# A change to a kernel

A Trainium2 kernel in raw Bass. Each change is traced through the code before it is run; then its result is given, and at the end why.

## The inputs

From the reference program:

~~~python
kernel_name = 'mk_adaln_ffn_d1_seqx_r2_61f93a'
_drawn_inputs = setup_inputs
def setup_inputs(seed: int=0):
    np.random.seed(seed)
    _w = jnp.asarray
    def _rec_inputs():
        import jax
        import jax.numpy as jnp
        _rk = jax.random.key(seed)
        x = -7.109e-05 + 0.9999 * jax.random.normal(jax.random.fold_in(_rk, 1), (8, 512, 2048), jnp.float32)
        _lenS = 512 - jax.random.randint(jax.random.fold_in(_rk, 7), (8,), 0, max(1, 512 // 4) + 1, jnp.int32)
        _lenS2 = 512 - jax.random.randint(jax.random.fold_in(_rk, 8), (8,), 0, max(1, 512 // 4) + 1, jnp.int32)
        itok_B_4_50 = jax.random.randint(jax.random.fold_in(_rk, 11), (8,), 4, 51, jnp.int32)
        return (x, itok_B_4_50)
    x, itok_B_4_50 = _rec_inputs()
    def _L0_cond_setup():
        import jax, jax.numpy as jnp
        import numpy as np
        RANK = 16
        ALPHA = 16.0
        SCALING = ALPHA / RANK
        key = jax.random.key(seed)
        k1, k2, k3, k4 = jax.random.split(key, 4)
        batch, n_tok, d_in, d_out, n_adapters, rank = (8, 1024, 2048, 2048, 64, RANK)
        x = jax.random.normal(k1, (batch, n_tok, d_in), dtype=jnp.float32)
        A = jax.random.normal(k2, (n_adapters, d_out, rank), dtype=jnp.float32) * 0.02
        B = jax.random.normal(k3, (n_adapters, rank, d_in), dtype=jnp.float32)
        adapter_ids = jax.random.randint(k4, (batch,), 0, n_adapters, dtype=jnp.int32)
        return {'x': x, 'A': A, 'B': B, 'adapter_ids': adapter_ids}
    _L0_cond_all = _L0_cond_setup()
    _L0_cond_in = {k: v for k, v in _L0_cond_all.items() if k in ('A', 'B')}
    del _L0_cond_all
    def _L0_ffn_setup():
        import jax, jax.numpy as jnp
        import numpy as np
        BATCH, TOK, DIM, OUT = (4, 1024, 2048, 2048)
        E, R, TOP_K = (8, 16, 2)
        SCALING = 16.0 / R
        key = jax.random.key(seed)
        ks = jax.random.split(key, 6)
        return {'x': jax.random.normal(ks[0], (BATCH, TOK, DIM), dtype=jnp.float32), 'W_base': jax.random.normal(ks[1], (OUT, DIM), dtype=jnp.float32) / np.sqrt(DIM), 'b_base': jax.random.normal(ks[2], (OUT,), dtype=jnp.float32) * 0.01, 'W_gate': jax.random.normal(ks[3], (E, DIM), dtype=jnp.float32) * 0.01, 'A': jax.random.normal(ks[4], (E, R, DIM), dtype=jnp.float32) / np.sqrt(DIM), 'B': jax.random.normal(ks[5], (OUT, OUT // OUT * R * 0 + R), dtype=jnp.float32)[None].repeat(E, 0) * 0.0 + jax.random.normal(ks[5], (E, OUT, R), dtype=jnp.float32) * 0.02}
    _L0_ffn_all = _L0_ffn_setup()
    _L0_ffn_in = {k: v for k, v in _L0_ffn_all.items() if k in ('W_base', 'b_base', 'W_gate', 'A', 'B')}
    del _L0_ffn_all
    return {'x': x, 'itok_B_4_50': itok_B_4_50, 'L0_cond_A': _L0_cond_in['A'], 'L0_cond_B': _L0_cond_in['B'], 'L0_ffn_W_base': _L0_ffn_in['W_base'], 'L0_ffn_b_base': _L0_ffn_in['b_base'], 'L0_ffn_W_gate': _L0_ffn_in['W_gate'], 'L0_ffn_A': _L0_ffn_in['A'], 'L0_ffn_B': _L0_ffn_in['B']}
def setup_inputs(seed=0):
    import zlib
    import numpy as np
    out = dict(_drawn_inputs(seed))
    spreads = {}
    factors = {'L0_ffn_b_base': 8.0}
    for name, (base, spread) in spreads.items():
        noise = np.random.default_rng([zlib.crc32(name.encode()), seed]).standard_normal(out[name].shape)
        drawn = base * np.exp(spread * noise) if base else spread * noise
        out[name] = jnp.asarray(drawn.astype(out[name].dtype))
    for name, factor in factors.items():
        out[name] = (out[name] * factor).astype(out[name].dtype)
    return out
~~~

## The kernel

This version passes the check below.

~~~python
from contextlib import ExitStack
import concourse.bass as bass
from concourse import mybir
F32 = mybir.dt.float32
BF16 = mybir.dt.bfloat16
I32 = mybir.dt.int32
ALU = mybir.AluOpType
ACT = mybir.ActivationFunctionType
AX_X = mybir.AxisListType.X
P = 128
BATCH, TOK, DIM = 8, 512, 2048
RANK = 16
EXPERTS = 8
CH = DIM // P
QUARTERS = 4
QW = DIM // QUARTERS
QC = CH // QUARTERS
SLOTS = 4
ROUNDS = BATCH // SLOTS
STRIPS = 4
SUB = TOK // P
OUT_BANKS = 4
PARTS = 3
HOLD = RANK + EXPERTS
def adaln_ffn_kernel(nc, xT, ids, A, B, WT, bias, WgT, AeT, BeT, fold, spread, block8, rank_desc, ident, out):
    with ExitStack() as ctx:
        def sb(name, shape, dt):
            return ctx.enter_context(nc.sbuf_tensor(name, shape, dt))
        def ps(name, shape):
            return ctx.enter_context(nc.psum_tensor(name, shape, F32))
        def sem(name):
            return ctx.enter_context(nc.semaphore(name))
        x_sb = sb("x_sb", [P, SLOTS, CH, TOK], F32)
        w_ring = x_sb[:, SLOTS - 1, :, :].rearrange("p (s c) n -> p s c n", s=QUARTERS)
        aeT_sb = x_sb[:, SLOTS - 2, 0:QC, :].rearrange("p c n -> p (c n)").rearrange(
            "p (c n) -> p c n", c=CH)
        early = x_sb[:, SLOTS - 2, QC:3 * QC, :].rearrange("p c n -> p (c n)")
        a_raw = early[:, 0:DIM].rearrange("p (b c r) -> p b c r", b=BATCH, c=CH)
        own_sb = early[:, DIM:DIM + BATCH * P].rearrange("p (b k r) -> p b k r", b=BATCH, r=RANK)
        a_m1 = sb("a_m1", [P, DIM], F32)
        a_sb = a_m1[:, :].rearrange("p (c b r) -> p c b r", c=CH, b=BATCH)
        a_cols = a_m1[:, :].rearrange("p (c k) -> p c k", c=CH)
        m0_sb = sb("m0_sb", [P, DIM], F32)
        m_sb = [m0_sb, a_m1]
        b_raw = sb("b_raw", [P, SLOTS, CH, RANK], F32)
        b_sb = sb("b_sb", [P, SLOTS, CH, 2, RANK], F32)
        be_sb = sb("be_sb", [P, DIM], F32)
        wg_sb = sb("wg_sb", [P, CH, EXPERTS], F32)
        bias_sb = sb("bias_sb", [P, CH], F32)
        ids_sb = sb("ids_sb", [1, BATCH], I32)
        g_parts = sb("g_parts", [P, PARTS, DIM], BF16)
        g_rest = sb("g_rest", [P, 2, QW], F32)
        g_stack = sb("g_stack", [PARTS * RANK, 2, DIM], BF16)
        lg_sb = sb("lg_sb", [P, HOLD], F32)
        head_sb = sb("head_sb", [P, BATCH, HOLD], F32)
        h_sb = sb("h_sb", [P, BATCH, RANK], F32)
        hd_sb = sb("hd_sb", [P, 2, EXPERTS, RANK], F32)
        fold_sb = sb("fold_sb", [PARTS * RANK, P], BF16)
        block8_sb = sb("block8_sb", [P, EXPERTS, RANK], F32)
        desc_sb = sb("desc_sb", [P, SUB, EXPERTS], F32)
        ident_sb = sb("ident_sb", [P, P], F32)
        bx_sb = sb("bx_sb", [P, TOK], F32)
        hold_sb = sb("hold_sb", [P, SUB, HOLD], F32)
        z_sb = sb("z_sb", [P, SUB, EXPERTS, RANK], F32)
        zt_sb = sb("zt_sb", [P, 2, TOK], F32)
        e_a = sb("e_a", [P, SUB, EXPERTS], F32)
        e_b = sb("e_b", [P, SUB, EXPERTS], F32)
        e_c = sb("e_c", [P, SUB, EXPERTS], F32)
        e_d = sb("e_d", [P, SUB, EXPERTS], F32)
        col = sb("col", [P, 8, SUB], F32)
        out_ps = [ps(f"out_ps{i}", [P, TOK]) for i in range(OUT_BANKS)]
        m_ps = [ps(f"m_ps{i}", [P, QW]) for i in range(2)]
        bx_ps = ps("bx_ps", [P, TOK])
        tok_ps = ps("tok_ps", [P, TOK])
        hold_ps = tok_ps[:, 0:SUB * HOLD].rearrange("p (s h) -> p s h", s=SUB)
        head_ps = tok_ps[:, 0:BATCH * HOLD].rearrange("p (b h) -> p b h", b=BATCH)
        ids_loaded = sem("ids_loaded")
        a_loaded = sem("a_loaded")
        be_loaded = sem("be_loaded")
        ae_loaded = sem("ae_loaded")
        consts_loaded = sem("consts_loaded")
        b_loaded = [sem(f"b_loaded{i}") for i in range(SLOTS)]
        a_packed = sem("a_packed")
        own_ready = sem("own_ready")
        b_ready = sem("b_ready")
        w_loaded = [sem(f"w_loaded{i}") for i in range(QUARTERS)]
        w_used = sem("w_used")
        x_loaded = [sem(f"x_loaded{i}") for i in range(SLOTS)]
        x_stored = [sem(f"x_stored{i}") for i in range(SLOTS)]
        h_done = sem("h_done")
        lg_done = sem("lg_done")
        head_done = sem("head_done")
        ps_read = sem("ps_read")
        g_part1 = sem("g_part1")
        g_part2 = sem("g_part2")
        g_part3 = sem("g_part3")
        g_stacked = [sem(f"g_stacked{i}") for i in range(2)]
        hd_ready = sem("hd_ready")
        bx_done = sem("bx_done")
        bx_ready = sem("bx_ready")
        hold_done = sem("hold_done")
        step = sem("step")
        shifted = sem("shifted")
        exp_ready = sem("exp_ready")
        route_ready = sem("route_ready")
        z_ready = sem("z_ready")
        zt_done = sem("zt_done")
        zt_ready = sem("zt_ready")
        m_done = sem("m_done")
        m_ready = sem("m_ready")
        out_done = sem("out_done")
        out_ready = sem("out_ready")
        N_CONSTS = 7
        block = ctx.enter_context(nc.Block())
        @block.sync
        def _(sp):
            sp.dma_start(ids_sb[:, :], ids).then_inc(ids_loaded, 16)
            sp.wait_ge(ids_loaded, 16)
            which = [sp.value_load(ids_sb[0:1, b:b + 1], min_val=0, max_val=A.shape[0] - 1) for b in range(BATCH)]
            for b in range(BATCH):
                sp.dma_start(a_raw[:, b:b + 1, :, :], A[bass.ds(which[b], 1)].rearrange("a p c r -> p a c r")).then_inc(a_loaded, 16)
            sp.dma_start(aeT_sb, AeT).then_inc(ae_loaded, 16)
            def load_w(q, s):
                sp.dma_start(w_ring[:, s, :, :], WT[q, s]).then_inc(w_loaded[s], 16)
            def load_x(b, s):
                sp.dma_start(b_raw[:, s:s + 1, :, :], B[bass.ds(which[b], 1)].rearrange("a p c r -> p a c r")).then_inc(b_loaded[s], 16)
                for q in range(QUARTERS):
                    sp.dma_start(x_sb[:, s, q * QC:(q + 1) * QC, :], xT[b, q]).then_inc(x_loaded[s], 16)
            for s in range(QUARTERS):
                load_w(0, s)
            with sp.Fori(1, QUARTERS) as q:
                for s in range(QUARTERS):
                    sp.wait_ge(w_used, q * QUARTERS + (s + 1 - QUARTERS))
                    sp.dma_start(w_ring[:, s, :, :], WT[bass.ds(q, 1), s].rearrange("a p c n -> p (a c) n")).then_inc(w_loaded[s], 16)
            sp.dma_start(be_sb[:, :], BeT).then_inc(be_loaded, 16)
            load_x(0, 0)
            load_x(1, 1)
            sp.wait_ge(head_done, 1)
            load_x(2, 2)
            sp.wait_ge(w_used, QUARTERS * QUARTERS)
            load_x(3, 3)
            def store(b, s):
                for q in range(QUARTERS):
                    sp.wait_ge(out_ready, b * CH + (q + 1) * QC)
                    sp.dma_start(out[b, q], x_sb[:, s, q * QC:(q + 1) * QC, :]).then_inc(x_stored[s], 16)
            for s in range(SLOTS):
                store(s, s)
                if s > 0:
                    sp.wait_ge(x_stored[s - 1], 16 * QUARTERS)
                    load_x(SLOTS + s - 1, s - 1)
            sp.wait_ge(x_stored[SLOTS - 1], 16 * QUARTERS)
            load_x(BATCH - 1, SLOTS - 1)
            for s in range(SLOTS):
                store(SLOTS + s, s)
            for s in range(SLOTS):
                sp.wait_ge(x_stored[s], ROUNDS * 16 * QUARTERS)
        @block.gpsimd
        def _(pool):
            def double_b(b):
                pool.wait_ge(b_loaded[b % SLOTS], 16 * (b // SLOTS + 1))
                if b >= SLOTS:
                    pool.wait_ge(bx_done, b - SLOTS + 1)
                pool.tensor_copy(b_sb[:, b % SLOTS, :, :, :],
                                 b_raw[:, b % SLOTS, :, :].unsqueeze(2).to_broadcast([P, CH, 2, RANK])).then_inc(b_ready, 1)
            for b in range(SLOTS):
                double_b(b)
            pool.wait_ge(g_part3, QUARTERS)
            for b in range(BATCH):
                if b >= 2:
                    pool.wait_ge(m_done, (b - 1) * QUARTERS)
                for k in range(PARTS):
                    pool.dma_start(g_stack[k * RANK:(k + 1) * RANK, b % 2, :],
                                   g_parts[b * RANK:(b + 1) * RANK, k, :]).then_inc(g_stacked[b % 2], 16)
                if 3 <= b < 3 + SLOTS:
                    double_b(b - 3 + SLOTS)
        @block.scalar
        def _(act):
            act.dma_start(wg_sb[:, :, :], WgT).then_inc(consts_loaded, 16)
            act.dma_start(bias_sb[:, :], bias).then_inc(consts_loaded, 16)
            act.dma_start(fold_sb[:, :], fold).then_inc(consts_loaded, 16)
            act.dma_start(block8_sb[:, :, :], block8).then_inc(consts_loaded, 16)
            act.dma_start(desc_sb[:, :, :], rank_desc).then_inc(consts_loaded, 16)
            act.dma_start(ident_sb[:, :], ident).then_inc(consts_loaded, 16)
            act.dma_start(lg_sb[:, 0:RANK], spread).then_inc(consts_loaded, 16)
            act.wait_ge(a_loaded, 16 * BATCH)
            act.activation(a_sb[:, :, BATCH // 2:, :], a_raw[:, BATCH // 2:, :, :].rearrange("p b c r -> p c b r"),
                           ACT.Copy).then_inc(a_packed, 1)
            with act.Fori(0, QUARTERS // 2) as h:
                for j in range(2):
                    act.wait_ge(w_used, h * (2 * QUARTERS) + (j + 1) * QUARTERS)
                    act.activation(g_parts[:, 0, bass.ds(h * (2 * QW) + j * QW, QW)], m_ps[j][:, :], ACT.Copy).then_inc(g_part1, 1)
                    act.wait_ge(ps_read, h * 2 + (j + 4))
                    act.activation(g_parts[:, 1, bass.ds(h * (2 * QW) + j * QW, QW)], g_rest[:, j, :], ACT.Copy).then_inc(g_part2, 1)
            def copy_m(g, s, q):
                act.wait_ge(m_done, g * (SLOTS * QUARTERS) + (s * QUARTERS + q + 1))
                if s >= 2:
                    act.wait_ge(out_done, g * (SLOTS * CH) + (s - 1) * CH)
                act.activation(m_sb[s % 2][:, q * QW:(q + 1) * QW], m_ps[q % 2][:, :], ACT.Copy).then_inc(m_ready, 1)
            with act.Fori(0, ROUNDS) as g:
                for s in range(SLOTS):
                    act.wait_ge(bx_done, g * SLOTS + (s + 1))
                    if s >= 1:
                        act.wait_ge(hold_done, g * SLOTS + s)
                    act.activation(bx_sb[:, :], bx_ps[:, :], ACT.Copy).then_inc(bx_ready, 1)
                    copy_m(g, s, 0)
                    act.wait_ge(shifted, g * SLOTS + (s + 1))
                    act.activation(e_b[:, :, :], e_a[:, :, :], ACT.Exp).then_inc(exp_ready, 1)
                    for q in range(1, QUARTERS):
                        copy_m(g, s, q)
                    act.wait_ge(zt_done, g * SLOTS + (s + 1))
                    act.activation(zt_sb[:, s % 2, :], bx_ps[:, :], ACT.Copy).then_inc(zt_ready, 1)
                act.wait_ge(out_done, g * (SLOTS * CH) + SLOTS * CH)
        @block.vector
        def _(dve):
            dve.wait_ge(consts_loaded, 16 * N_CONSTS)
            dve.tensor_copy(own_sb, ident_sb[:, :].rearrange("p (b r) -> p b r", b=BATCH).unsqueeze(2).to_broadcast(
                [P, BATCH, P // RANK, RANK])).then_inc(own_ready, 1)
            dve.wait_ge(a_loaded, 16 * BATCH)
            dve.tensor_copy(a_sb[:, :, 0:BATCH // 2, :],
                            a_raw[:, 0:BATCH // 2, :, :].rearrange("p b c r -> p c b r")).then_inc(a_packed, 1)
            dve.wait_ge(h_done, 1)
            dve.tensor_copy(h_sb[:, :, :].rearrange("p b r -> p (b r)"), bx_ps[:, 0:P]).then_inc(ps_read, 1)
            dve.wait_ge(lg_done, 1)
            dve.tensor_scalar(lg_sb[:, RANK:HOLD], tok_ps[:, 0:EXPERTS], 0.5, None, ALU.mult).then_inc(ps_read, 1)
            dve.wait_ge(head_done, 1)
            dve.tensor_copy(head_sb[:, :, :], head_ps).then_inc(ps_read, 1)
            with dve.Fori(0, QUARTERS // 2) as h:
                for j in range(2):
                    part = bass.ds(h * (2 * QW) + j * QW, QW)
                    dve.wait_ge(g_part1, h * 2 + (j + 1))
                    dve.tensor_tensor(g_rest[:, j, :], m_ps[j][:, :], g_parts[:, 0, part], ALU.subtract).then_inc(ps_read, 1)
                    dve.wait_ge(g_part2, h * 2 + (j + 1))
                    dve.tensor_tensor(g_parts[:, 2, part], g_rest[:, j, :], g_parts[:, 1, part], ALU.subtract).then_inc(g_part3, 1)
            def wide(c):
                return col[:, c, :].unsqueeze(2).to_broadcast([P, SUB, EXPERTS])
            N_STEPS = 20
            def routing(g, s):
                count = [0]
                def then(ins):
                    count[0] += 1
                    ins.then_inc(step, 1)
                    dve.wait_ge(step, g * (SLOTS * N_STEPS) + (s * N_STEPS + count[0]))
                dve.wait_ge(hold_done, g * SLOTS + (s + 1))
                then(dve.tensor_copy(hold_sb[:, :, :], hold_ps))
                logits = hold_sb[:, :, RANK:HOLD]
                then(dve.tensor_reduce(col[:, 0, :], logits, AX_X, ALU.max))
                dve.tensor_tensor(e_a[:, :, :], logits, wide(0), ALU.subtract).then_inc(shifted, 1)
                dve.wait_ge(exp_ready, g * SLOTS + (s + 1))
                then(dve.tensor_reduce(col[:, 1, :], e_b[:, :, :], AX_X, ALU.add))
                then(dve.reciprocal(col[:, 2, :], col[:, 1, :]))
                then(dve.tensor_tensor(e_a[:, :, :], e_b[:, :, :], wide(2), ALU.mult))
                then(dve.tensor_reduce(col[:, 3, :], e_a[:, :, :], AX_X, ALU.max))
                then(dve.tensor_tensor(e_b[:, :, :], e_a[:, :, :], wide(3), ALU.is_equal))
                then(dve.tensor_tensor(e_c[:, :, :], e_b[:, :, :], desc_sb[:, :, :], ALU.mult))
                then(dve.tensor_reduce(col[:, 4, :], e_c[:, :, :], AX_X, ALU.max))
                then(dve.tensor_tensor(e_b[:, :, :], e_c[:, :, :], wide(4), ALU.is_equal))
                then(dve.scalar_tensor_tensor(out=e_c[:, :, :], in0=e_b[:, :, :], scalar=-2.0, in1=e_a[:, :, :],
                                              op0=ALU.mult, op1=ALU.add))
                then(dve.tensor_reduce(col[:, 5, :], e_c[:, :, :], AX_X, ALU.max))
                then(dve.tensor_tensor(e_d[:, :, :], e_c[:, :, :], wide(5), ALU.is_equal))
                then(dve.tensor_tensor(e_c[:, :, :], e_d[:, :, :], desc_sb[:, :, :], ALU.mult))
                then(dve.tensor_reduce(col[:, 6, :], e_c[:, :, :], AX_X, ALU.max))
                then(dve.tensor_tensor(e_d[:, :, :], e_c[:, :, :], wide(6), ALU.is_equal))
                then(dve.tensor_tensor(e_c[:, :, :], e_b[:, :, :], e_d[:, :, :], ALU.add))
                then(dve.tensor_tensor(e_d[:, :, :], e_a[:, :, :], e_c[:, :, :], ALU.mult))
                then(dve.tensor_reduce(col[:, 7, :], e_d[:, :, :], AX_X, ALU.add))
                then(dve.reciprocal(col[:, 0, :], col[:, 7, :]))
                assert count[0] == N_STEPS
                dve.tensor_tensor(e_a[:, :, :], e_d[:, :, :], wide(0), ALU.mult).then_inc(route_ready, 1)
                dve.wait_ge(route_ready, g * SLOTS + (s + 1))
                if s >= 1:
                    dve.wait_ge(zt_done, g * SLOTS + s)
                for t in range(SUB):
                    z = dve.tensor_tensor(z_sb[:, t, :, :],
                                          hold_sb[:, t, 0:RANK].unsqueeze(1).to_broadcast([P, EXPERTS, RANK]),
                                          e_a[:, t, :].unsqueeze(2).to_broadcast([P, EXPERTS, RANK]), ALU.mult)
                z.then_inc(z_ready, 1)
            def diagonal(g, s):
                if s >= 2:
                    dve.wait_ge(m_done, g * (SLOTS * QUARTERS) + (s - 1) * QUARTERS)
                b_h = h_sb[:, bass.ds(g * SLOTS + s, 1), :]
                dve.tensor_tensor(hd_sb[:, s % 2, :, :], b_h.to_broadcast([P, EXPERTS, RANK]), block8_sb[:, :, :],
                                  ALU.mult).then_inc(hd_ready, 1)
            def finish(g, s, chunks):
                for c in chunks:
                    dve.wait_ge(out_done, g * (SLOTS * CH) + (s * CH + c + 1))
                    dve.scalar_tensor_tensor(out=x_sb[:, s, c, :], in0=out_ps[c % OUT_BANKS][:, :],
                                             scalar=bias_sb[:, c:c + 1], in1=x_sb[:, s, c, :],
                                             op0=ALU.add, op1=ALU.add).then_inc(out_ready, 1)
            with dve.Fori(0, ROUNDS) as g:
                diagonal(g, 0)
                routing(g, 0)
                for s in range(SLOTS):
                    last = s == SLOTS - 1
                    if not last:
                        diagonal(g, s + 1)
                    finish(g, s, range(0, 8))
                    if not last:
                        routing(g, s + 1)
                    finish(g, s, range(8, CH))
        @block.tensor
        def _(pe):
            pe.wait_ge(a_packed, 2)
            pe.wait_ge(ae_loaded, 16)
            for c in range(CH):
                mm = pe.matmul(bx_ps[:, 0:P], aeT_sb[:, c, :], a_cols[:, c, :], start=(c == 0), stop=(c == CH - 1))
            mm.then_inc(h_done, 1)
            pe.wait_ge(consts_loaded, 16 * N_CONSTS)
            for c in range(CH):
                mm = pe.matmul(tok_ps[:, 0:EXPERTS], a_cols[:, c, :], wg_sb[:, c, :], start=(c == 0), stop=(c == CH - 1))
            mm.then_inc(lg_done, 1)
            pe.wait_ge(own_ready, 1)
            pe.wait_ge(ps_read, 2)
            for b in range(BATCH):
                own = own_sb[:, b, :, :].rearrange("p k r -> p (k r)")
                mm = pe.matmul(head_ps[:, b, :], own, lg_sb[:, :], start=True, stop=True)
            mm.then_inc(head_done, 1)
            with pe.Fori(0, QUARTERS // 2) as h:
                for j in range(2):
                    pe.wait_ge(ps_read, h * 2 + (j + 2))
                    for s in range(QUARTERS):
                        pe.wait_ge(w_loaded[s], h * 32 + 16 * (j + 1))
                        for i in range(QC):
                            c = s * QC + i
                            mm = pe.matmul(m_ps[j][:, :], a_cols[:, c, :], w_ring[:, s, i, :],
                                           start=(c == 0), stop=(c == CH - 1))
                        mm.then_inc(w_used, 1)
            def multiply_b(g, s):
                pe.wait_ge(x_loaded[s], g * (16 * QUARTERS) + 16 * QUARTERS)
                pe.wait_ge(b_ready, g * SLOTS + (s + 1))
                if s >= 1:
                    pe.wait_ge(zt_ready, g * SLOTS + s)
                for c in range(CH):
                    j = c % STRIPS
                    own = b_sb[:, s, c, :, :].rearrange("p k r -> p (k r)")
                    mm = pe.matmul(bx_ps[32 * j:32 * (j + 1), :], own, x_sb[:, s, c, :],
                                   start=(c < STRIPS), stop=(c >= CH - STRIPS))
                mm.then_inc(bx_done, 1)
            def multiply_head(g, s):
                pe.wait_ge(bx_ready, g * SLOTS + (s + 1))
                if s >= 1:
                    pe.wait_ge(z_ready, g * SLOTS + s)
                for t in range(SUB):
                    mm = pe.matmul(hold_ps[:, t, :], bx_sb[:, t * P:(t + 1) * P],
                                   head_sb[:, bass.ds(g * SLOTS + s, 1), :].rearrange("p a h -> p (a h)"),
                                   start=True, stop=True)
                mm.then_inc(hold_done, 1)
            def multiply_m(g, s, quarters):
                for q in quarters:
                    if q == 0:
                        pe.wait_ge(hd_ready, g * SLOTS + (s + 1))
                        pe.wait_ge(g_stacked[s % 2], g * (2 * 16 * PARTS) + (s // 2 + 1) * 16 * PARTS)
                    if s * QUARTERS + q >= 2:
                        pe.wait_ge(m_ready, g * (SLOTS * QUARTERS) + (s * QUARTERS + q - 1))
                    part = slice(q * QW, (q + 1) * QW)
                    pe.matmul(m_ps[q % 2][:, :], hd_sb[:, s % 2, :, :].rearrange("p e r -> p (e r)"), be_sb[:, part],
                              start=True, stop=False)
                    pe.matmul(m_ps[q % 2][:, :], fold_sb[:, :], g_stack[:, s % 2, part],
                              start=False, stop=True).then_inc(m_done, 1)
            def turn_z(g, s):
                pe.wait_ge(z_ready, g * SLOTS + (s + 1))
                for t in range(SUB):
                    mm = pe.transpose(bx_ps[:, t * P:(t + 1) * P], z_sb[:, t, :, :].rearrange("p e r -> p (e r)"),
                                      ident_sb[:, :])
                mm.then_inc(zt_done, 1)
            def multiply_out(g, s, chunks):
                for c in chunks:
                    if c == 0:
                        pe.wait_ge(zt_ready, g * SLOTS + (s + 1))
                    if c % QC == 0:
                        pe.wait_ge(m_ready, g * (SLOTS * QUARTERS) + (s * QUARTERS + c // QC + 1))
                    if s * CH + c >= OUT_BANKS:
                        pe.wait_ge(out_ready, g * (SLOTS * CH) + (s * CH + c + 1 - OUT_BANKS))
                    pe.matmul(out_ps[c % OUT_BANKS][:, :], m_sb[s % 2][:, c * P:(c + 1) * P], zt_sb[:, s % 2, :],
                              start=True, stop=True).then_inc(out_done, 1)
            pe.wait_ge(be_loaded, 16)
            pe.wait_ge(ps_read, 3 + QUARTERS)
            with pe.Fori(0, ROUNDS) as g:
                multiply_b(g, 0)
                multiply_head(g, 0)
                multiply_m(g, 0, range(QUARTERS))
                turn_z(g, 0)
                for s in range(SLOTS):
                    nxt = s + 1 < SLOTS
                    multiply_out(g, s, range(0, 4))
                    if nxt:
                        multiply_b(g, s + 1)
                    multiply_out(g, s, range(4, 8))
                    if nxt:
                        multiply_head(g, s + 1)
                        multiply_m(g, s + 1, range(0, 2))
                    multiply_out(g, s, range(8, 12))
                    if nxt:
                        multiply_m(g, s + 1, range(2, 4))
                        turn_z(g, s + 1)
                    multiply_out(g, s, range(12, 16))
                pe.wait_ge(out_ready, g * (SLOTS * CH) + SLOTS * CH)
def kernel(x, itok_B_4_50, L0_cond_A, L0_cond_B, L0_ffn_W_base, L0_ffn_b_base, L0_ffn_W_gate, L0_ffn_A, L0_ffn_B):
    import ml_dtypes
    import numpy as np
    import concourse.bacc as bacc
    from concourse.bass_utils import run_bass_kernel_spmd
    def lay(a):
        return np.ascontiguousarray(a)
    x, W = np.asarray(x), np.asarray(L0_ffn_W_base)
    eye, rank_eye = np.eye(P, dtype=np.float32), np.eye(RANK, dtype=np.float32)
    arrays = {
        "xT": lay(x.reshape(BATCH, TOK, QUARTERS, QC, P).transpose(0, 2, 4, 3, 1)),
        "ids": lay(np.asarray(itok_B_4_50).reshape(1, BATCH)),
        "A": lay(np.asarray(L0_cond_A).reshape(-1, P, CH, RANK)),
        "B": lay(np.asarray(L0_cond_B).reshape(-1, RANK, CH, P).transpose(0, 3, 2, 1)),
        "WT": lay(W.reshape(QUARTERS, QW, P, QUARTERS, QC).transpose(0, 3, 2, 4, 1)),
        "bias": lay(np.asarray(L0_ffn_b_base).reshape(CH, P).T),
        "WgT": lay(np.asarray(L0_ffn_W_gate).reshape(EXPERTS, P, CH).transpose(1, 2, 0)),
        "AeT": lay(np.asarray(L0_ffn_A).reshape(EXPERTS * RANK, P, CH).transpose(1, 2, 0)),
        "BeT": lay(np.asarray(L0_ffn_B).transpose(0, 2, 1).reshape(EXPERTS * RANK, DIM)),
        "fold": lay(np.tile(rank_eye, (PARTS, EXPERTS)).astype(ml_dtypes.bfloat16)),
        "spread": lay(np.tile(rank_eye * 0.5, (BATCH, 1))),
        "block8": lay(np.kron(np.eye(EXPERTS, dtype=np.float32), np.ones((RANK, RANK), np.float32)).reshape(P, EXPERTS, RANK)),
        "rank_desc": lay(np.broadcast_to(np.arange(EXPERTS, 0, -1, dtype=np.float32), (P, SUB, EXPERTS))),
        "ident": eye,
    }
    nc = bacc.Bacc("TRN2", target_bir_lowering=False, num_devices=1)
    args = [nc.dram_tensor(name, a.shape, mybir.dt.from_np(a.dtype), kind="ExternalInput").ap()
            for name, a in arrays.items()]
    out = nc.dram_tensor("out", (BATCH, QUARTERS, P, QC, TOK), F32, kind="ExternalOutput").ap()
    adaln_ffn_kernel(nc, *args, out)
    r = run_bass_kernel_spmd(nc, [arrays], core_ids=[0])
    got = r.results[0]["out"].reshape(BATCH, QUARTERS, P, QC, TOK)
    return lay(got.transpose(0, 4, 1, 3, 2).reshape(BATCH, TOK, DIM))
~~~

## The check

Each version is built for the chip and then run in the instruction-level simulator with its race detector on. The run must end, and the outputs must be finite and agree with the reference within bounds. A version can fail by a data race, a semaphore race, a deadlock, NaN or inf, wrong values, a read of memory that it has not written, or a refusal by the build. The simulator fills memory that was never written with NaN and refuses most reads of bytes that still belong to an earlier tile.

## Change 1, to the kernel above

~~~diff
--- before.py
+++ after.py
@@ -22,6 +22,13 @@
 OUT_BANKS = 4
 PARTS = 3
 HOLD = RANK + EXPERTS
+HALF = P // 2
+HX = EXPERTS // 2
+PAIRS = QUARTERS // 2
+A_STEPS = 2
+G_STEPS = A_STEPS + QUARTERS
+def place(b):
+    return 2 * (b % SLOTS) + b // SLOTS
 def adaln_ffn_kernel(nc, xT, ids, A, B, WT, bias, WgT, AeT, BeT, fold, spread, block8, rank_desc, ident, out):
     with ExitStack() as ctx:
         def sb(name, shape, dt):
@@ -50,12 +57,13 @@
         ids_sb = sb("ids_sb", [1, BATCH], I32)
         g_parts = sb("g_parts", [P, PARTS, DIM], BF16)
         g_rest = sb("g_rest", [P, 2, QW], F32)
-        g_stack = sb("g_stack", [PARTS * RANK, 2, DIM], BF16)
+        g_swap = sb("g_swap", [P, PARTS, DIM], BF16)
         lg_sb = sb("lg_sb", [P, HOLD], F32)
         head_sb = sb("head_sb", [P, BATCH, HOLD], F32)
         h_sb = sb("h_sb", [P, BATCH, RANK], F32)
         hd_sb = sb("hd_sb", [P, 2, EXPERTS, RANK], F32)
-        fold_sb = sb("fold_sb", [PARTS * RANK, P], BF16)
+        fold_sb = sb("fold_sb", [P, HX, HX * RANK], BF16)
+        fold_cur = sb("fold_cur", [P, 2, HX * RANK], BF16)
         block8_sb = sb("block8_sb", [P, EXPERTS, RANK], F32)
         desc_sb = sb("desc_sb", [P, SUB, EXPERTS], F32)
         ident_sb = sb("ident_sb", [P, P], F32)
@@ -79,6 +87,7 @@
         be_loaded = sem("be_loaded")
         ae_loaded = sem("ae_loaded")
         consts_loaded = sem("consts_loaded")
+        ident_loaded = sem("ident_loaded")
         b_loaded = [sem(f"b_loaded{i}") for i in range(SLOTS)]
         a_packed = sem("a_packed")
         own_ready = sem("own_ready")
@@ -90,11 +99,12 @@
         h_done = sem("h_done")
         lg_done = sem("lg_done")
         head_done = sem("head_done")
-        ps_read = sem("ps_read")
+        dve_early = sem("dve_early")
         g_part1 = sem("g_part1")
         g_part2 = sem("g_part2")
         g_part3 = sem("g_part3")
-        g_stacked = [sem(f"g_stacked{i}") for i in range(2)]
+        act_swapped = sem("act_swapped")
+        dve_swapped = sem("dve_swapped")
         hd_ready = sem("hd_ready")
         bx_done = sem("bx_done")
         bx_ready = sem("bx_ready")
@@ -110,35 +120,51 @@
         m_ready = sem("m_ready")
         out_done = sem("out_done")
         out_ready = sem("out_ready")
-        N_CONSTS = 7
+        N_CONSTS = 6
         block = ctx.enter_context(nc.Block())
+        def gather_a(eng, b, index):
+            p = place(b)
+            eng.dma_start(a_raw[:, p:p + 1, :, :], A[bass.ds(index, 1)].rearrange("a p c r -> p a c r")).then_inc(a_loaded, 16)
+        def pack_a(c0, copy):
+            return copy(a_sb[:, c0:c0 + QC, :, :], a_raw[:, :, c0:c0 + QC, :].rearrange("p b c r -> p c b r"))
         @block.sync
         def _(sp):
             sp.dma_start(ids_sb[:, :], ids).then_inc(ids_loaded, 16)
-            sp.wait_ge(ids_loaded, 16)
-            which = [sp.value_load(ids_sb[0:1, b:b + 1], min_val=0, max_val=A.shape[0] - 1) for b in range(BATCH)]
-            for b in range(BATCH):
-                sp.dma_start(a_raw[:, b:b + 1, :, :], A[bass.ds(which[b], 1)].rearrange("a p c r -> p a c r")).then_inc(a_loaded, 16)
-            sp.dma_start(aeT_sb, AeT).then_inc(ae_loaded, 16)
             def load_w(q, s):
                 sp.dma_start(w_ring[:, s, :, :], WT[q, s]).then_inc(w_loaded[s], 16)
-            def load_x(b, s):
+            for s in range(2):
+                load_w(0, s)
+            sp.wait_ge(ids_loaded, 16)
+            which = [None] * BATCH
+            for b in range(0, BATCH, 2):
+                which[b] = sp.value_load(ids_sb[0:1, b:b + 1], min_val=0, max_val=A.shape[0] - 1)
+                gather_a(sp, b, which[b])
+            for s in range(2, QUARTERS):
+                load_w(0, s)
+            for b in range(1, BATCH, 2):
+                which[b] = sp.value_load(ids_sb[0:1, b:b + 1], min_val=0, max_val=B.shape[0] - 1)
+            def load_b(b, s):
                 sp.dma_start(b_raw[:, s:s + 1, :, :], B[bass.ds(which[b], 1)].rearrange("a p c r -> p a c r")).then_inc(b_loaded[s], 16)
-                for q in range(QUARTERS):
+            def load_x(b, s, quarters=range(QUARTERS)):
+                for q in quarters:
                     sp.dma_start(x_sb[:, s, q * QC:(q + 1) * QC, :], xT[b, q]).then_inc(x_loaded[s], 16)
-            for s in range(QUARTERS):
-                load_w(0, s)
+            load_b(0, 0)
             with sp.Fori(1, QUARTERS) as q:
                 for s in range(QUARTERS):
                     sp.wait_ge(w_used, q * QUARTERS + (s + 1 - QUARTERS))
                     sp.dma_start(w_ring[:, s, :, :], WT[bass.ds(q, 1), s].rearrange("a p c n -> p (a c) n")).then_inc(w_loaded[s], 16)
+                sp.dma_start(x_sb[:, 0, bass.ds(q * QC - QC, QC), :],
+                             xT[0, bass.ds(q - 1, 1)].rearrange("a p c n -> p (a c) n")).then_inc(x_loaded[0], 16)
+            sp.dma_start(aeT_sb, AeT).then_inc(ae_loaded, 16)
+            load_x(0, 0, [QUARTERS - 1])
             sp.dma_start(be_sb[:, :], BeT).then_inc(be_loaded, 16)
-            load_x(0, 0)
+            load_b(1, 1)
             load_x(1, 1)
+            sp.wait_ge(w_used, QUARTERS * QUARTERS)
             sp.wait_ge(head_done, 1)
-            load_x(2, 2)
-            sp.wait_ge(w_used, QUARTERS * QUARTERS)
-            load_x(3, 3)
+            for s in range(2, SLOTS):
+                load_b(s, s)
+                load_x(s, s)
             def store(b, s):
                 for q in range(QUARTERS):
                     sp.wait_ge(out_ready, b * CH + (q + 1) * QC)
@@ -147,8 +173,10 @@
                 store(s, s)
                 if s > 0:
                     sp.wait_ge(x_stored[s - 1], 16 * QUARTERS)
+                    load_b(SLOTS + s - 1, s - 1)
                     load_x(SLOTS + s - 1, s - 1)
             sp.wait_ge(x_stored[SLOTS - 1], 16 * QUARTERS)
+            load_b(BATCH - 1, SLOTS - 1)
             load_x(BATCH - 1, SLOTS - 1)
             for s in range(SLOTS):
                 store(SLOTS + s, s)
@@ -162,75 +190,81 @@
                     pool.wait_ge(bx_done, b - SLOTS + 1)
                 pool.tensor_copy(b_sb[:, b % SLOTS, :, :, :],
                                  b_raw[:, b % SLOTS, :, :].unsqueeze(2).to_broadcast([P, CH, 2, RANK])).then_inc(b_ready, 1)
-            for b in range(SLOTS):
+            for b in range(BATCH):
                 double_b(b)
-            pool.wait_ge(g_part3, QUARTERS)
-            for b in range(BATCH):
-                if b >= 2:
-                    pool.wait_ge(m_done, (b - 1) * QUARTERS)
-                for k in range(PARTS):
-                    pool.dma_start(g_stack[k * RANK:(k + 1) * RANK, b % 2, :],
-                                   g_parts[b * RANK:(b + 1) * RANK, k, :]).then_inc(g_stacked[b % 2], 16)
-                if 3 <= b < 3 + SLOTS:
-                    double_b(b - 3 + SLOTS)
         @block.scalar
         def _(act):
+            act.wait_ge(ids_loaded, 16)
+            for b in range(1, BATCH, 2):
+                gather_a(act, b, act.value_load(ids_sb[0:1, b:b + 1], min_val=0, max_val=A.shape[0] - 1))
+            act.dma_start(ident_sb[:, :], ident).then_inc(ident_loaded, 16)
             act.dma_start(wg_sb[:, :, :], WgT).then_inc(consts_loaded, 16)
             act.dma_start(bias_sb[:, :], bias).then_inc(consts_loaded, 16)
-            act.dma_start(fold_sb[:, :], fold).then_inc(consts_loaded, 16)
+            act.dma_start(fold_sb[:, :, :], fold).then_inc(consts_loaded, 16)
             act.dma_start(block8_sb[:, :, :], block8).then_inc(consts_loaded, 16)
             act.dma_start(desc_sb[:, :, :], rank_desc).then_inc(consts_loaded, 16)
-            act.dma_start(ident_sb[:, :], ident).then_inc(consts_loaded, 16)
             act.dma_start(lg_sb[:, 0:RANK], spread).then_inc(consts_loaded, 16)
             act.wait_ge(a_loaded, 16 * BATCH)
-            act.activation(a_sb[:, :, BATCH // 2:, :], a_raw[:, BATCH // 2:, :, :].rearrange("p b c r -> p c b r"),
-                           ACT.Copy).then_inc(a_packed, 1)
+            for c0 in (QC, 3 * QC):
+                pack_a(c0, lambda o, i: act.activation(o, i, ACT.Copy)).then_inc(a_packed, 1)
             with act.Fori(0, QUARTERS // 2) as h:
                 for j in range(2):
+                    part = bass.ds(h * (2 * QW) + j * QW, QW)
                     act.wait_ge(w_used, h * (2 * QUARTERS) + (j + 1) * QUARTERS)
-                    act.activation(g_parts[:, 0, bass.ds(h * (2 * QW) + j * QW, QW)], m_ps[j][:, :], ACT.Copy).then_inc(g_part1, 1)
-                    act.wait_ge(ps_read, h * 2 + (j + 4))
-                    act.activation(g_parts[:, 1, bass.ds(h * (2 * QW) + j * QW, QW)], g_rest[:, j, :], ACT.Copy).then_inc(g_part2, 1)
-            def copy_m(g, s, q):
-                act.wait_ge(m_done, g * (SLOTS * QUARTERS) + (s * QUARTERS + q + 1))
+                    act.activation(g_parts[:, 0, part], m_ps[j][:, :], ACT.Copy).then_inc(g_part1, 1)
+                    act.wait_ge(dve_early, h * 2 + (A_STEPS + j + 1))
+                    act.activation(g_parts[:, 1, part], g_rest[:, j, :], ACT.Copy).then_inc(g_part2, 1)
+                    act.wait_ge(g_part2, h * 2 + (j + 1))
+                    for k in range(2):
+                        act.activation(g_swap[0:HALF, k, part], g_parts[HALF:P, k, part], ACT.Copy)
+                        act.activation(g_swap[HALF:P, k, part], g_parts[0:HALF, k, part], ACT.Copy).then_inc(act_swapped, 1)
+            def copy_m(g, s, pair):
+                act.wait_ge(m_done, g * (SLOTS * PAIRS) + (s * PAIRS + pair + 1))
                 if s >= 2:
                     act.wait_ge(out_done, g * (SLOTS * CH) + (s - 1) * CH)
-                act.activation(m_sb[s % 2][:, q * QW:(q + 1) * QW], m_ps[q % 2][:, :], ACT.Copy).then_inc(m_ready, 1)
+                for i in range(2):
+                    for j in range(2):
+                        q = 2 * pair + (i ^ j)
+                        copied = act.activation(m_sb[s % 2][HALF * i:HALF * (i + 1), q * QW:(q + 1) * QW],
+                                                m_ps[i][HALF * j:HALF * (j + 1), :], ACT.Copy)
+                copied.then_inc(m_ready, 1)
             with act.Fori(0, ROUNDS) as g:
                 for s in range(SLOTS):
                     act.wait_ge(bx_done, g * SLOTS + (s + 1))
                     if s >= 1:
                         act.wait_ge(hold_done, g * SLOTS + s)
                     act.activation(bx_sb[:, :], bx_ps[:, :], ACT.Copy).then_inc(bx_ready, 1)
-                    copy_m(g, s, 0)
                     act.wait_ge(shifted, g * SLOTS + (s + 1))
                     act.activation(e_b[:, :, :], e_a[:, :, :], ACT.Exp).then_inc(exp_ready, 1)
-                    for q in range(1, QUARTERS):
-                        copy_m(g, s, q)
+                    for pair in range(PAIRS):
+                        copy_m(g, s, pair)
                     act.wait_ge(zt_done, g * SLOTS + (s + 1))
                     act.activation(zt_sb[:, s % 2, :], bx_ps[:, :], ACT.Copy).then_inc(zt_ready, 1)
                 act.wait_ge(out_done, g * (SLOTS * CH) + SLOTS * CH)
         @block.vector
         def _(dve):
-            dve.wait_ge(consts_loaded, 16 * N_CONSTS)
+            dve.wait_ge(a_loaded, 16 * BATCH)
+            for c0 in (0, 2 * QC):
+                pack_a(c0, dve.tensor_copy).then_inc(dve_early, 1)
+            dve.wait_ge(ident_loaded, 16)
             dve.tensor_copy(own_sb, ident_sb[:, :].rearrange("p (b r) -> p b r", b=BATCH).unsqueeze(2).to_broadcast(
                 [P, BATCH, P // RANK, RANK])).then_inc(own_ready, 1)
-            dve.wait_ge(a_loaded, 16 * BATCH)
-            dve.tensor_copy(a_sb[:, :, 0:BATCH // 2, :],
-                            a_raw[:, 0:BATCH // 2, :, :].rearrange("p b c r -> p c b r")).then_inc(a_packed, 1)
-            dve.wait_ge(h_done, 1)
-            dve.tensor_copy(h_sb[:, :, :].rearrange("p b r -> p (b r)"), bx_ps[:, 0:P]).then_inc(ps_read, 1)
-            dve.wait_ge(lg_done, 1)
-            dve.tensor_scalar(lg_sb[:, RANK:HOLD], tok_ps[:, 0:EXPERTS], 0.5, None, ALU.mult).then_inc(ps_read, 1)
-            dve.wait_ge(head_done, 1)
-            dve.tensor_copy(head_sb[:, :, :], head_ps).then_inc(ps_read, 1)
             with dve.Fori(0, QUARTERS // 2) as h:
                 for j in range(2):
                     part = bass.ds(h * (2 * QW) + j * QW, QW)
                     dve.wait_ge(g_part1, h * 2 + (j + 1))
-                    dve.tensor_tensor(g_rest[:, j, :], m_ps[j][:, :], g_parts[:, 0, part], ALU.subtract).then_inc(ps_read, 1)
+                    dve.tensor_tensor(g_rest[:, j, :], m_ps[j][:, :], g_parts[:, 0, part], ALU.subtract).then_inc(dve_early, 1)
                     dve.wait_ge(g_part2, h * 2 + (j + 1))
                     dve.tensor_tensor(g_parts[:, 2, part], g_rest[:, j, :], g_parts[:, 1, part], ALU.subtract).then_inc(g_part3, 1)
+                    dve.wait_ge(g_part3, h * 2 + (j + 1))
+                    dve.tensor_copy(g_swap[0:HALF, 2, part], g_parts[HALF:P, 2, part])
+                    dve.tensor_copy(g_swap[HALF:P, 2, part], g_parts[0:HALF, 2, part]).then_inc(dve_swapped, 1)
+            dve.wait_ge(lg_done, 1)
+            dve.tensor_scalar(lg_sb[:, RANK:HOLD], tok_ps[:, 0:EXPERTS], 0.5, None, ALU.mult).then_inc(dve_early, 1)
+            dve.wait_ge(h_done, 1)
+            dve.tensor_copy(h_sb[:, :, :].rearrange("p b r -> p (b r)"), bx_ps[:, 0:P]).then_inc(dve_early, 1)
+            dve.wait_ge(head_done, 1)
+            dve.tensor_copy(head_sb[:, :, :], head_ps).then_inc(dve_early, 1)
             def wide(c):
                 return col[:, c, :].unsqueeze(2).to_broadcast([P, SUB, EXPERTS])
             N_STEPS = 20
@@ -277,16 +311,19 @@
                 z.then_inc(z_ready, 1)
             def diagonal(g, s):
                 if s >= 2:
-                    dve.wait_ge(m_done, g * (SLOTS * QUARTERS) + (s - 1) * QUARTERS)
-                b_h = h_sb[:, bass.ds(g * SLOTS + s, 1), :]
-                dve.tensor_tensor(hd_sb[:, s % 2, :, :], b_h.to_broadcast([P, EXPERTS, RANK]), block8_sb[:, :, :],
-                                  ALU.mult).then_inc(hd_ready, 1)
+                    dve.wait_ge(m_done, g * (SLOTS * PAIRS) + (s - 1) * PAIRS)
+                dve.tensor_tensor(hd_sb[:, s % 2, :, :], h_sb[:, bass.ds(g + 2 * s, 1), :].to_broadcast([P, EXPERTS, RANK]),
+                                  block8_sb[:, :, :], ALU.mult).then_inc(hd_ready, 1)
+                dve.tensor_copy(fold_cur[:, s % 2, :],
+                                fold_sb[:, bass.ds(g + 2 * (s % 2), 1), :].rearrange("p a k -> p (a k)")).then_inc(hd_ready, 1)
             def finish(g, s, chunks):
                 for c in chunks:
                     dve.wait_ge(out_done, g * (SLOTS * CH) + (s * CH + c + 1))
                     dve.scalar_tensor_tensor(out=x_sb[:, s, c, :], in0=out_ps[c % OUT_BANKS][:, :],
                                              scalar=bias_sb[:, c:c + 1], in1=x_sb[:, s, c, :],
                                              op0=ALU.add, op1=ALU.add).then_inc(out_ready, 1)
+            dve.wait_ge(dve_early, G_STEPS + 3)
+            dve.wait_ge(consts_loaded, 16 * N_CONSTS)
             with dve.Fori(0, ROUNDS) as g:
                 diagonal(g, 0)
                 routing(g, 0)
@@ -300,24 +337,12 @@
                     finish(g, s, range(8, CH))
         @block.tensor
         def _(pe):
-            pe.wait_ge(a_packed, 2)
-            pe.wait_ge(ae_loaded, 16)
-            for c in range(CH):
-                mm = pe.matmul(bx_ps[:, 0:P], aeT_sb[:, c, :], a_cols[:, c, :], start=(c == 0), stop=(c == CH - 1))
-            mm.then_inc(h_done, 1)
-            pe.wait_ge(consts_loaded, 16 * N_CONSTS)
-            for c in range(CH):
-                mm = pe.matmul(tok_ps[:, 0:EXPERTS], a_cols[:, c, :], wg_sb[:, c, :], start=(c == 0), stop=(c == CH - 1))
-            mm.then_inc(lg_done, 1)
-            pe.wait_ge(own_ready, 1)
-            pe.wait_ge(ps_read, 2)
-            for b in range(BATCH):
-                own = own_sb[:, b, :, :].rearrange("p k r -> p (k r)")
-                mm = pe.matmul(head_ps[:, b, :], own, lg_sb[:, :], start=True, stop=True)
-            mm.then_inc(head_done, 1)
+            for n in range(2):
+                pe.wait_ge(dve_early, n + 1)
+                pe.wait_ge(a_packed, n + 1)
             with pe.Fori(0, QUARTERS // 2) as h:
                 for j in range(2):
-                    pe.wait_ge(ps_read, h * 2 + (j + 2))
+                    pe.wait_ge(dve_early, h * 2 + (j + A_STEPS - 1))
                     for s in range(QUARTERS):
                         pe.wait_ge(w_loaded[s], h * 32 + 16 * (j + 1))
                         for i in range(QC):
@@ -325,6 +350,20 @@
                             mm = pe.matmul(m_ps[j][:, :], a_cols[:, c, :], w_ring[:, s, i, :],
                                            start=(c == 0), stop=(c == CH - 1))
                         mm.then_inc(w_used, 1)
+            pe.wait_ge(consts_loaded, 16 * N_CONSTS)
+            for c in range(CH):
+                mm = pe.matmul(tok_ps[:, 0:EXPERTS], a_cols[:, c, :], wg_sb[:, c, :], start=(c == 0), stop=(c == CH - 1))
+            mm.then_inc(lg_done, 1)
+            pe.wait_ge(ae_loaded, 16)
+            for c in range(CH):
+                mm = pe.matmul(bx_ps[:, 0:P], aeT_sb[:, c, :], a_cols[:, c, :], start=(c == 0), stop=(c == CH - 1))
+            mm.then_inc(h_done, 1)
+            pe.wait_ge(own_ready, 1)
+            pe.wait_ge(dve_early, G_STEPS + 1)
+            for b in range(BATCH):
+                own = own_sb[:, b, :, :].rearrange("p k r -> p (k r)")
+                mm = pe.matmul(head_ps[:, b, :], own, lg_sb[:, :], start=True, stop=True)
+            mm.then_inc(head_done, 1)
             def multiply_b(g, s):
                 pe.wait_ge(x_loaded[s], g * (16 * QUARTERS) + 16 * QUARTERS)
                 pe.wait_ge(b_ready, g * SLOTS + (s + 1))
@@ -342,21 +381,29 @@
                     pe.wait_ge(z_ready, g * SLOTS + s)
                 for t in range(SUB):
                     mm = pe.matmul(hold_ps[:, t, :], bx_sb[:, t * P:(t + 1) * P],
-                                   head_sb[:, bass.ds(g * SLOTS + s, 1), :].rearrange("p a h -> p (a h)"),
+                                   head_sb[:, bass.ds(g + 2 * s, 1), :].rearrange("p a h -> p (a h)"),
                                    start=True, stop=True)
                 mm.then_inc(hold_done, 1)
-            def multiply_m(g, s, quarters):
-                for q in quarters:
-                    if q == 0:
-                        pe.wait_ge(hd_ready, g * SLOTS + (s + 1))
-                        pe.wait_ge(g_stacked[s % 2], g * (2 * 16 * PARTS) + (s // 2 + 1) * 16 * PARTS)
-                    if s * QUARTERS + q >= 2:
-                        pe.wait_ge(m_ready, g * (SLOTS * QUARTERS) + (s * QUARTERS + q - 1))
-                    part = slice(q * QW, (q + 1) * QW)
-                    pe.matmul(m_ps[q % 2][:, :], hd_sb[:, s % 2, :, :].rearrange("p e r -> p (e r)"), be_sb[:, part],
+            def multiply_m(g, s, pair):
+                diagonals = pe.to_reg(g * (2 * SLOTS) + 2 * (s + 1))
+                pairs = pe.to_reg(g * (SLOTS * PAIRS) + (s * PAIRS + pair))
+                pe.wait_ge(be_loaded, 16)
+                if pair == 0:
+                    pe.wait_ge(hd_ready, diagonals)
+                if s * PAIRS + pair >= 1:
+                    pe.wait_ge(m_ready, pairs)
+                tiles = [(i, j, slice(HALF * i, HALF * (i + 1)),
+                          slice((2 * pair + (i ^ j)) * QW, (2 * pair + (i ^ j) + 1) * QW)) for i in range(2) for j in range(2)]
+                for i, j, rows, cols in tiles:
+                    pe.matmul(m_ps[i][HALF * j:HALF * (j + 1), :],
+                              hd_sb[rows, s % 2, HX * i:HX * (i + 1), :].rearrange("p e r -> p (e r)"), be_sb[rows, cols],
                               start=True, stop=False)
-                    pe.matmul(m_ps[q % 2][:, :], fold_sb[:, :], g_stack[:, s % 2, part],
-                              start=False, stop=True).then_inc(m_done, 1)
+                for k in range(PARTS):
+                    for i, j, rows, cols in tiles:
+                        g_part = (g_parts if i == s // 2 else g_swap)[rows, k, cols]
+                        mm = pe.matmul(m_ps[i][HALF * j:HALF * (j + 1), :], fold_cur[rows, s % 2, :], g_part,
+                                       start=False, stop=(k == PARTS - 1))
+                mm.then_inc(m_done, 1)
             def turn_z(g, s):
                 pe.wait_ge(z_ready, g * SLOTS + (s + 1))
                 for t in range(SUB):
@@ -367,18 +414,20 @@
                 for c in chunks:
                     if c == 0:
                         pe.wait_ge(zt_ready, g * SLOTS + (s + 1))
-                    if c % QC == 0:
-                        pe.wait_ge(m_ready, g * (SLOTS * QUARTERS) + (s * QUARTERS + c // QC + 1))
+                    if c % (2 * QC) == 0:
+                        pe.wait_ge(m_ready, g * (SLOTS * PAIRS) + (s * PAIRS + c // (2 * QC) + 1))
                     if s * CH + c >= OUT_BANKS:
                         pe.wait_ge(out_ready, g * (SLOTS * CH) + (s * CH + c + 1 - OUT_BANKS))
                     pe.matmul(out_ps[c % OUT_BANKS][:, :], m_sb[s % 2][:, c * P:(c + 1) * P], zt_sb[:, s % 2, :],
                               start=True, stop=True).then_inc(out_done, 1)
-            pe.wait_ge(be_loaded, 16)
-            pe.wait_ge(ps_read, 3 + QUARTERS)
+            pe.wait_ge(act_swapped, 2 * QUARTERS)
+            pe.wait_ge(dve_swapped, QUARTERS)
+            pe.wait_ge(dve_early, G_STEPS + 3)
             with pe.Fori(0, ROUNDS) as g:
                 multiply_b(g, 0)
                 multiply_head(g, 0)
-                multiply_m(g, 0, range(QUARTERS))
+                for pair in range(PAIRS):
+                    multiply_m(g, 0, pair)
                 turn_z(g, 0)
                 for s in range(SLOTS):
                     nxt = s + 1 < SLOTS
@@ -388,10 +437,10 @@
                     multiply_out(g, s, range(4, 8))
                     if nxt:
                         multiply_head(g, s + 1)
-                        multiply_m(g, s + 1, range(0, 2))
+                        multiply_m(g, s + 1, 0)
                     multiply_out(g, s, range(8, 12))
                     if nxt:
-                        multiply_m(g, s + 1, range(2, 4))
+                        multiply_m(g, s + 1, 1)
                         turn_z(g, s + 1)
                     multiply_out(g, s, range(12, 16))
                 pe.wait_ge(out_ready, g * (SLOTS * CH) + SLOTS * CH)
@@ -414,7 +463,8 @@
         "WgT": lay(np.asarray(L0_ffn_W_gate).reshape(EXPERTS, P, CH).transpose(1, 2, 0)),
         "AeT": lay(np.asarray(L0_ffn_A).reshape(EXPERTS * RANK, P, CH).transpose(1, 2, 0)),
         "BeT": lay(np.asarray(L0_ffn_B).transpose(0, 2, 1).reshape(EXPERTS * RANK, DIM)),
-        "fold": lay(np.tile(rank_eye, (PARTS, EXPERTS)).astype(ml_dtypes.bfloat16)),
+        "fold": lay(np.tile(np.eye(HALF, dtype=np.float32).reshape(HALF, HX, 1, RANK), (2, 1, HX, 1)).reshape(
+            P, HX, HALF).astype(ml_dtypes.bfloat16)),
         "spread": lay(np.tile(rank_eye * 0.5, (BATCH, 1))),
         "block8": lay(np.kron(np.eye(EXPERTS, dtype=np.float32), np.ones((RANK, RANK), np.float32)).reshape(P, EXPERTS, RANK)),
         "rank_desc": lay(np.broadcast_to(np.arange(EXPERTS, 0, -1, dtype=np.float32), (P, SUB, EXPERTS))),
~~~

### Trace

1. The diff, hunk by hunk.
 - `place(b)` and HALF, HX, PAIRS, A_STEPS=2, G_STEPS=6 are new.
 - `g_stack` becomes `g_swap` [128,3,2048] bf16. `fold_sb` grows and `fold_cur` is new.
 - `ps_read` becomes `dve_early`. `ident_loaded`, `act_swapped` and `dve_swapped` are new. N_CONSTS is 6.
 - A gathers are split between SP and ACT. W, x slot 0 and aeT loads are reordered, and `load_b` is separate.
 - Pool loses the stacking DMAs.
 - ACT packs chunk groups, swaps halves of `g_parts`, and copies M per pair.
 - DVE packs first, moves lg/h/head after the G loop, and writes `fold_cur`.
 - PE runs the G loop first and forms M in 64x64 tiles over `m_ps[0..1]`.
 - The host `fold` array changes.

2. Space. x_sb takes 131072 B, a_m1+m0 16384, b_raw 4096, b_sb 8192, be 8192, wg/bias/ids 608, and g_parts 12288. g_rest takes 4096 and g_swap 12288, for 197216 so far. Adding lg 96, head 768, h 512, hd 1024, fold 512, fold_cur 256, block8 512, desc 128 and ident 512 gives 201536. Then bx 2048, hold 384, z 2048, zt 4096, e_* 512 and col 128 give 210752. The Trainium skill's SBUF page gives about 208 KiB usable, so it fits by about 2,100 B. PSUM stays at 8 banks.

3. A gathers. SP issues b=0,2,4,6 and ACT b=1,3,5,7, all on `a_loaded`. Can a partial count pass? Both consumers wait for 128, the full total, which the DMA page of the Trainium skill says means every byte has landed. ACT reads `ids_sb` after `ids_loaded` 16.

4. Packing. DVE packs chunks 0-3 and 8-11, raising `dve_early` to 1 and 2. ACT packs 4-7 and 12-15, raising `a_packed` to 1 and 2. PE waits for both at 2 before any `a_cols` read. The APs keep three free dims.

5. G loop counts. PE waits `h*2 + (j + 1)`: 1, 2, 3, 4. Value 3 is the first `g_rest` subtract, the DVE read of m_ps[0], and that read follows `g_part1`, so ACT's read is done as well. ACT waits `h*2 + (A_STEPS + j + 1)`: 3, 4, 5, 6, each matching its own subtract. `g_rest[j]` at h=1 is rewritten after DVE waited `g_part2` 1 or 2. Those hold.

6. Swap copies. ACT waits `g_part2` for its own write of part 1. Part 0 was finished before `dve_early` could rise. DVE waits `g_part3` before copying part 2. `act_swapped` gets 2 per trip, 8 in all; `dve_swapped` gets 4. PE waits 8 and 4, so every half of g_swap is written. The uncounted first copy of each pair precedes the counted one on a FIFO engine. Starts 0 and 64 with 64 partitions are single-input moves in SBUF.

7. Late heads. PE runs lg (tok_ps), h (bx_ps), then waits `dve_early` 7 before the head matmuls. DVE order is lg=7, h=8, head=9. So lg is evacuated before tok_ps is rewritten. G_STEPS+3=9 before the main loop frees bx_ps, tok_ps and both m_ps banks. lg_sb's spread columns are covered by PE's `consts_loaded` 96. Ident reaches PE through `own_ready`, which follows `ident_loaded`. DVE waits consts before block8, desc, bias and fold_sb.

8. Aliases. w_ring is slot 3, and aeT, a_raw and own are in slot 2. Do x loads overtake them? Slots 2 and 3 wait `w_used` 16 and `head_done`. The latter follows the aeT reads, both packs and the own reads. Slot 0 quarters load at `q*QC-QC` = 0, 4, 8 in the Fori, then 12, totalling 64 on x_loaded[0]; slot 0 aliases nothing. SP reaches aeT once w_used reaches 12, with no dependence on h_done, so there is no cycle.

9. Pool. `double_b(4)` waits b_loaded[0] 32 and bx_done 1; `double_b(7)` waits b_loaded[3] 32 and bx_done 4. A new b_raw load follows x_stored, hence bx_done and b_ready, of the old one. This holds.

10. Batch placement. Batch g*4+s sits at 2s+g: batch 0 at 0, batch 5 at 3, batch 7 at 7. `h_sb` and `head_sb` use g+2s. Rows are 16(2s+g), so s//2 names the 64-row half and g+2(s%2) the group inside it. `fold[row,a,(e,r)]` is 1 for row%64 = 16a+r, from the (128,4,4,16) tile. For i != s//2, g_swap rows of half i hold the other half. The product is G_b[r] for each expert, as required.

11. M tiles. Tile (i,j) uses rows 64i of hd and be, columns for experts 4i..4i+3, and output partitions 64j of m_ps[i]. hd is block diagonal, so the dropped rows are zero. ACT copies m_ps[i] half j to m_sb rows 64i, quarter 2*pair+(i^j), the same formula as `cols`. Do different row tiles share a bank, which the PSUM page forbids at one time? i=0 writes m_ps[0] and i=1 writes m_ps[1]. The two j groups share a bank in disjoint quadrants; each `start=True` clears only its own quadrants, so neither loses bits.

12. Main loop counts. m_done and m_ready rise once per pair, 8 per round. Pair (s,p) waits m_ready 8g+2s+p, all earlier pairs copied, protecting both banks. For g=1, s=0, p=0 there is no wait, but `multiply_out` had waited m_ready 8. Chunks 0 and 8 wait 8g+2s+1 and +2. hd_ready rises by two per diagonal, and PE waits 8g+2(s+1). For fold_cur slot reuse at s=2, DVE waits m_done 8g+2; at g=1 the finished out_done covers slots 0 and 1. `to_reg` is evaluated inside the loop body; whether its registers fit is not printed.

13. Does moving Exp before `copy_m` close a cycle? At s+1, ACT needs `shifted`, DVE needs hold_done and finish of chunks 0-7. PE issues those chunks, the head and pair 0 before it needs the new m_ready for pair 1. Pair 0 itself needs only slot s's copies. Chunks 8-11 need out_ready up to 16s+8, which DVE gives before routing. For s=3, copy_m waits out_done 16g*4+32, slot 1 finished, also issued earlier. The order drains. m_sb[1], aliasing a_cols, is written only after m_done, behind every a_cols matmul.

14. No fault emerged. The riskiest new access is PE's tiled read of g_swap with fold_cur into the split banks; it is closed by `pe.wait_ge(act_swapped, 2 * QUARTERS)`, `dve_swapped` 4 and the doubled hd_ready. What remains is builder behaviour for `to_reg` and the tight SBUF. The version is expected to pass.

Verdict before the run: it passes the check (chance of passing: 85 in 100).

### Result

The version passed the check.

## Why change 1 passed

A near version failed with a data race:

~~~text
RaceCondition: Single-core race (core 0)
READ(h_sb) without proper synchronization with prior op WRITE(h_sb) which is DVE instruction #21, but this READ is only synchronized with DVE instructions through #20.
Prior Instruction I-737 : DVE TensorCopy wait:S[h_done]>=1 out=[dt.float32@h_sb_set:[[128, 128], [1, 128]]] in=[dt.float32@bx_ps_set:[[512, 128], [1, 128]]]  update:S[dve_early]++1
Current Instruction I-745 : DVE TensorTensor out=[dt.float32@hd_sb_set:[[256, 128], [1, 128]]] in=[dt.float32@h_sb_set:R[DVE_tmp_750][[128, 128], [0, 8], [1, 16]], dt.float32@block8_sb_set:[[128, 128], [1, 128]]] op=AluOpType.mult  update:S[hd_ready]++1
~~~

From that version to this one:

~~~diff
--- before.py
+++ after.py
@@ -323,4 +323,6 @@
                                              scalar=bias_sb[:, c:c + 1], in1=x_sb[:, s, c, :],
                                              op0=ALU.add, op1=ALU.add).then_inc(out_ready, 1)
+            dve.wait_ge(dve_early, G_STEPS + 3)
+            dve.wait_ge(consts_loaded, 16 * N_CONSTS)
             with dve.Fori(0, ROUNDS) as g:
                 diagonal(g, 0)
~~~

The easy break is `h_sb`. DVE writes it with `dve.tensor_copy(h_sb...)` after `h_done`, and `diagonal(g, 0)` reads it on the same engine. The message reports the missing order, and the Vector page of the Trainium skill says that the pipeline DRAIN does not make a same-engine read after write safe: on DVE such a read needs a wait or an explicit drain.

The near version lacks `dve.wait_ge(dve_early, G_STEPS + 3)`. Its last ordering wait before the read is `head_done`. PE raises that after waiting only `dve_early` at `G_STEPS + 1` = 7, the count reached by the `lg_sb` write. The `h_sb` copy makes it 8 and the `head_sb` copy 9. The message matches: the reader is synchronized through #20, likely the `lg_sb` write, and the `h_sb` copy is #21. Waiting for 9 covers both later copies.

The kernel before the change needed no such line. There the `h_sb` copy came first, PE waited `ps_read` 2 before the head matmuls, and `head_done` carried that order back to DVE. This change moved `h_sb` behind `lg_sb`, so the chain lost it.

The added `consts_loaded` wait is not named by the message. PE already waits for it before `lg_done`, so DVE likely had that order through `lg_done`.

On a chip. No chip run of this version is shown, and a pass in the simulator leaves that open.

The trace in hindsight. Step 7 came nearest to the deciding line. It set out lg=7, h=8, head=9 and saw that PE waits only 7 before the head matmuls, but used 9 only for PE's release of the PSUM banks. For DVE it named only the consts wait, so the DVE read of `h_sb` was never tested and DVE's own wait for 9 was not credited. Step 14 put the main risk at `g_swap` and `fold_cur`, which the near run does not show.

The pass settles step 12's doubt about `to_reg` registers and step 2's total, 210752 B with about 2,100 B to spare, as far as the build goes.

To carry over. When setup work is reordered across engines, recheck each same-engine write and later read: of the reading engine's own earlier writes, a wait on another engine's semaphore covers only those which that engine's waits had covered, directly or through a chain of waits.
